# Expert stage and final combine merged into one block, with weight, hidden and PSUM storage reused for the combine

A Trainium2 kernel in raw Bass, reviewed for correctness before it was run.

## The reference

~~~python
import numpy as np
import jax
import jax.numpy as jnp
def _softmax(x, axis=-1):
    return jax.nn.softmax(x, axis=axis)
def _gelu(x):
    return jax.nn.gelu(x, approximate=True)
def _silu(x):
    return jax.nn.silu(x)
def _sigmoid(x):
    return jax.nn.sigmoid(x)
def _layernorm(x, axis=-1, eps=1e-05):
    m = jnp.mean(x, axis=axis, keepdims=True)
    v = jnp.var(x, axis=axis, keepdims=True)
    return (x - m) / jnp.sqrt(v + eps)
def _scatter_add(tgt, idx, src, axis=0):
    return tgt.at[idx].add(src)
def _segment_sum(src, seg, n):
    return jax.ops.segment_sum(src, seg, n)
kernel_name = 'mk_lm_tower_d1_tok_ids1024_r4_8096b7'
def setup_inputs(seed: int=0):
    np.random.seed(seed)
    _w = jnp.asarray
    def _rec_inputs():
        import jax
        import jax.numpy as jnp
        _rk = jax.random.key(seed)
        x = jax.random.randint(jax.random.fold_in(_rk, 1), (32, 128), 0, 64, jnp.int32)
        return x
    x = _rec_inputs()
    def _L0_tok_setup():
        import jax, jax.numpy as jnp
        import numpy as np
        B, S, E, C, H = (8, 256, 256, 64, 16)
        LN_EPS = 1e-05
        key = jax.random.key(seed)
        ks = jax.random.split(key, 12)
        sc = 0.02
        return {'input_seq': jax.random.randint(ks[0], (B, S), 0, C, dtype=jnp.int64), 'emb_W': jax.random.normal(ks[1], (E, C), jnp.float32) * sc, 'emb_b': jax.random.normal(ks[2], (E,), jnp.float32) * sc, 'Wq': jax.random.normal(ks[3], (E, E), jnp.float32) * sc, 'bq': jax.random.normal(ks[4], (E,), jnp.float32) * sc, 'Wk': jax.random.normal(ks[5], (E, E), jnp.float32) * sc, 'bk': jax.random.normal(ks[6], (E,), jnp.float32) * sc, 'Wv': jax.random.normal(ks[7], (E, E), jnp.float32) * sc, 'bv': jax.random.normal(ks[8], (E,), jnp.float32) * sc, 'Wo': jax.random.normal(ks[9], (E, E), jnp.float32) * sc, 'bo': jax.random.normal(ks[10], (E,), jnp.float32) * sc}
    _L0_tok_all = _L0_tok_setup()
    _L0_tok_in = {k: v for k, v in _L0_tok_all.items() if k in ('emb_W', 'emb_b', 'Wq', 'bq', 'Wk', 'bk', 'Wv', 'bv', 'Wo', 'bo')}
    del _L0_tok_all
    def _L0_attn_setup():
        import jax, jax.numpy as jnp
        import numpy as np
        B, S, HID, NH = (8, 1024, 256, 16)
        D = HID // NH
        LN_EPS = 1e-05
        def _l2norm(a):
            n = jnp.sqrt(jnp.sum(a * a, axis=-1, keepdims=True))
            return a / jnp.maximum(n, 1e-12)
        key = jax.random.key(seed)
        ks = jax.random.split(key, 8)
        s = 0.02
        x = jax.random.normal(ks[0], (B, S, HID), jnp.float32)
        Wq = jax.random.normal(ks[1], (HID, NH * D), jnp.float32) * s
        Wk = jax.random.normal(ks[2], (HID, NH * D), jnp.float32) * s
        Wv = jax.random.normal(ks[3], (HID, NH * D), jnp.float32) * s
        Wbeta = jax.random.normal(ks[4], (HID, NH), jnp.float32) * s
        Wg = jax.random.normal(ks[5], (HID, NH * D), jnp.float32) * s
        Wout = jax.random.normal(ks[6], (NH * D, HID), jnp.float32) * s
        ln_g = jnp.ones((NH * D,), jnp.float32)
        ln_b = jnp.zeros((NH * D,), jnp.float32)
        return {'x': x, 'Wq': Wq, 'Wk': Wk, 'Wv': Wv, 'Wbeta': Wbeta, 'Wg': Wg, 'Wout': Wout, 'ln_g': ln_g, 'ln_b': ln_b}
    _L0_attn_all = _L0_attn_setup()
    _L0_attn_in = {k: v for k, v in _L0_attn_all.items() if k in ('Wq', 'Wk', 'Wv', 'Wbeta', 'Wg', 'Wout', 'ln_g', 'ln_b')}
    del _L0_attn_all
    def _L0_ffn_setup():
        import jax, jax.numpy as jnp
        import numpy as np
        B, S, D, E, H, K = (64, 512, 256, 32, 1024, 8)
        key = jax.random.key(seed)
        k0, k1, k2, k3 = jax.random.split(key, 4)
        x = jax.random.normal(k0, (B, S, D), jnp.float32)
        gate_w = jax.random.normal(k1, (E, D), jnp.float32) * (1.0 / np.sqrt(D))
        gate_b = jnp.zeros((E,), jnp.float32)
        w1 = jax.random.normal(k2, (E, D + 1, H), jnp.float32) * (1.0 / np.sqrt(D + 1))
        w2 = jax.random.normal(k3, (E, H + 1, D), jnp.float32) * (1.0 / np.sqrt(H + 1))
        return {'x': x, 'gate_w': gate_w, 'gate_b': gate_b, 'w1': w1, 'w2': w2}
    _L0_ffn_all = _L0_ffn_setup()
    _L0_ffn_in = {k: v for k, v in _L0_ffn_all.items() if k in ('gate_w', 'gate_b', 'w1', 'w2')}
    del _L0_ffn_all
    return {'x': x, 'L0_tok_emb_W': _L0_tok_in['emb_W'], 'L0_tok_emb_b': _L0_tok_in['emb_b'], 'L0_tok_Wq': _L0_tok_in['Wq'], 'L0_tok_bq': _L0_tok_in['bq'], 'L0_tok_Wk': _L0_tok_in['Wk'], 'L0_tok_bk': _L0_tok_in['bk'], 'L0_tok_Wv': _L0_tok_in['Wv'], 'L0_tok_bv': _L0_tok_in['bv'], 'L0_tok_Wo': _L0_tok_in['Wo'], 'L0_tok_bo': _L0_tok_in['bo'], 'L0_attn_Wq': _L0_attn_in['Wq'], 'L0_attn_Wk': _L0_attn_in['Wk'], 'L0_attn_Wv': _L0_attn_in['Wv'], 'L0_attn_Wbeta': _L0_attn_in['Wbeta'], 'L0_attn_Wg': _L0_attn_in['Wg'], 'L0_attn_Wout': _L0_attn_in['Wout'], 'L0_attn_ln_g': _L0_attn_in['ln_g'], 'L0_attn_ln_b': _L0_attn_in['ln_b'], 'L0_ffn_gate_w': _L0_ffn_in['gate_w'], 'L0_ffn_gate_b': _L0_ffn_in['gate_b'], 'L0_ffn_w1': _L0_ffn_in['w1'], 'L0_ffn_w2': _L0_ffn_in['w2']}
def reference(x, L0_tok_emb_W, L0_tok_emb_b, L0_tok_Wq, L0_tok_bq, L0_tok_Wk, L0_tok_bk, L0_tok_Wv, L0_tok_bv, L0_tok_Wo, L0_tok_bo, L0_attn_Wq, L0_attn_Wk, L0_attn_Wv, L0_attn_Wbeta, L0_attn_Wg, L0_attn_Wout, L0_attn_ln_g, L0_attn_ln_b, L0_ffn_gate_w, L0_ffn_gate_b, L0_ffn_w1, L0_ffn_w2):
    import jax
    import jax.numpy as jnp
    def _L0_tok_ref(input_seq, emb_W, emb_b, Wq, bq, Wk, bk, Wv, bv, Wo, bo):
        import jax, jax.numpy as jnp
        import numpy as np
        B, S, E, C, H = (8, 256, 256, 64, 16)
        LN_EPS = 1e-05
        emb = emb_W.T[input_seq] + emb_b
        b, s, e = emb.shape
        d = e // H
        q = (emb @ Wq.T + bq).reshape(b, s, H, d)
        k = (emb @ Wk.T + bk).reshape(b, s, H, d)
        v = (emb @ Wv.T + bv).reshape(b, s, H, d)
        scores = jnp.einsum('bqhd,bkhd->bhqk', q, k) / jnp.sqrt(jnp.float32(d))
        probs = jax.nn.softmax(scores, axis=-1)
        ctx = jnp.einsum('bhqk,bkhd->bqhd', probs, v).reshape(b, s, e)
        attn_out = ctx @ Wo.T + bo
        y = attn_out + emb
        mu = jnp.mean(y, axis=(1, 2), keepdims=True)
        var = jnp.var(y, axis=(1, 2), keepdims=True)
        return (y - mu) / jnp.sqrt(var + LN_EPS)
    def _L0_attn_ref(x, Wq, Wk, Wv, Wbeta, Wg, Wout, ln_g, ln_b):
        import jax, jax.numpy as jnp
        import numpy as np
        B, S, HID, NH = (8, 1024, 256, 16)
        D = HID // NH
        LN_EPS = 1e-05
        def _l2norm(a):
            n = jnp.sqrt(jnp.sum(a * a, axis=-1, keepdims=True))
            return a / jnp.maximum(n, 1e-12)
        b, s, _ = x.shape
        nh = Wbeta.shape[1]
        d = Wq.shape[1] // nh
        q = _l2norm((x @ Wq).reshape(b, s, nh, d))
        k = _l2norm((x @ Wk).reshape(b, s, nh, d))
        v = (x @ Wv).reshape(b, s, nh, d)
        beta = jax.nn.sigmoid(x @ Wbeta)
        qT = jnp.moveaxis(q, 1, 0)
        kT = jnp.moveaxis(k, 1, 0)
        vT = jnp.moveaxis(v, 1, 0)
        bT = jnp.moveaxis(beta, 1, 0)
        state0 = jnp.zeros((b, nh, d, d), x.dtype)
        def step(state, inp):
            qt, kt, vt, bt = inp
            kk = kt[..., :, None] * kt[..., None, :]
            bb = bt[..., None, None]
            state = state * (1.0 - bb * kk) + bb * (vt[..., :, None] * kt[..., None, :])
            out_t = jnp.einsum('bhij,bhj->bhi', state, qt)
            return (state, out_t)
        _, outs = jax.lax.scan(step, state0, (qT, kT, vT, bT))
        out = jnp.moveaxis(outs, 0, 1).reshape(b, s, nh * d)
        mu = jnp.mean(out, axis=-1, keepdims=True)
        var = jnp.mean((out - mu) ** 2, axis=-1, keepdims=True)
        out = (out - mu) / jnp.sqrt(var + LN_EPS) * ln_g + ln_b
        out = out * jax.nn.silu(x @ Wg)
        return out @ Wout
    def _L0_ffn_ref(x, gate_w, gate_b, w1, w2):
        import jax, jax.numpy as jnp
        import numpy as np
        B, S, D, E, H, K = (64, 512, 256, 32, 1024, 8)
        b, s, d = x.shape
        logits = jnp.einsum('bsd,ed->bse', x, gate_w) + gate_b
        probs = jax.nn.softmax(logits, axis=-2)
        vals_t, idx_t = jax.lax.top_k(probs.transpose(0, 2, 1), K)
        vals = vals_t.transpose(0, 2, 1)
        idx = idx_t.transpose(0, 2, 1)
        flat_idx = idx.reshape(b, K * E)
        tok = jnp.take_along_axis(x, flat_idx[:, :, None], axis=1)
        tok = tok.reshape(b, K, E, d)
        merged = jnp.einsum('bked,bke->bed', tok, vals)
        ones = jnp.ones(merged.shape[:-1] + (1,), merged.dtype)
        h = jnp.einsum('bei,eih->beh', jnp.concatenate([merged, ones], -1), w1)
        h = jax.nn.gelu(h, approximate=False)
        o = jnp.einsum('bej,ejo->beo', jnp.concatenate([h, ones], -1), w2)
        out_tok = jnp.einsum('beo,bke->bkeo', o, vals).reshape(b, K * E, d)
        out = jnp.zeros_like(x).at[jnp.arange(b)[:, None], flat_idx].add(out_tok)
        return out
    h = _L0_tok_ref(x, L0_tok_emb_W, L0_tok_emb_b, L0_tok_Wq, L0_tok_bq, L0_tok_Wk, L0_tok_bk, L0_tok_Wv, L0_tok_bv, L0_tok_Wo, L0_tok_bo)
    h = h + _L0_attn_ref(_layernorm(h, axis=-1), L0_attn_Wq, L0_attn_Wk, L0_attn_Wv, L0_attn_Wbeta, L0_attn_Wg, L0_attn_Wout, L0_attn_ln_g, L0_attn_ln_b)
    h = h + _L0_ffn_ref(_layernorm(h, axis=-1), L0_ffn_gate_w, L0_ffn_gate_b, L0_ffn_w1, L0_ffn_w2)
    return h
_drawn_inputs = setup_inputs
def setup_inputs(seed=0):
    import zlib
    import numpy as np
    out = dict(_drawn_inputs(seed))
    spreads = {'L0_attn_ln_g': (1.0, 0.6), 'L0_attn_ln_b': (0.0, 0.8), 'L0_ffn_gate_b': (0.0, 2.0)}
    factors = {'L0_tok_Wq': 200.0,
     'L0_tok_bq': 200.0,
     'L0_tok_Wk': 200.0,
     'L0_tok_bk': 200.0,
     'L0_ffn_gate_w': 8.0,
     'L0_ffn_w1': 8.0,
     'L0_ffn_w2': 8.0}
    for name, (base, spread) in spreads.items():
        noise = np.random.default_rng([zlib.crc32(name.encode()), seed]).standard_normal(out[name].shape)
        drawn = base * np.exp(spread * noise) if base else spread * noise
        out[name] = jnp.asarray(drawn.astype(out[name].dtype))
    for name, factor in factors.items():
        out[name] = (out[name] * factor).astype(out[name].dtype)
    return out
~~~

## The kernel before

This version passed the check below.

Parts that the change does not touch are left out, as marked.

~~~python
import concourse.bass as bass
from concourse import mybir
from contextlib import ExitStack
F32 = mybir.dt.float32
I32 = mybir.dt.int32
ALU = mybir.AluOpType
ACT = mybir.ActivationFunctionType
AX = mybir.AxisListType
P = 128
B, T = 32, 128
E, C = 256, 64
H, D = 16, 16
X, HID, TOPK = 32, 1024, 8
KT = E // P
PAIRS = B // 2
HP = H // 2
GB = P // H
QB = P // X
QUADS = B // QB
NPROJ = 4 * E + H
HT = HID // P
EPS = 1e-5
BIG = 1e30
START = 16
class Chain:
    def __init__(self, eng, sem):
        self.eng, self.sem, self.base, self.k, self.i, self.per, self.first = eng, sem, 0, 0, None, 0, 0
    def value(self):
        if self.i is None:
            return self.base + self.k
        return self.i * self.per + (self.base + self.k - self.first * self.per)
    def link(self, ins):
        self.k += 1
        ins.then_inc(self.sem, 1)
        self.eng.wait_ge(self.sem, self.value())
    def enter(self, i, per, first=0):
        self.base, self.k, self.i, self.per, self.first = self.base + self.k, 0, i, per, first
# ... lines 38 to 40 left out
def tower(nc, a, out):
    with ExitStack() as life:
        sems = {}
        fresh = []
        def sem(name):
            assert name not in sems, name
            sems[name] = life.enter_context(nc.semaphore(name))
            if "chain" not in name:
                fresh.append(sems[name])
            return sems[name]
        def sb(ctx, name, shape, dt=F32, side=None):
            return ctx.enter_context(nc.sbuf_tensor(name, shape, dt, **({"side": side} if side else {})))
        def pb(ctx, name, width):
            return ctx.enter_context(nc.psum_tensor(name, [P, width], F32))
# ... lines 55 to 59 left out
        m["rec_out"] = nc.dram_tensor("rec_out", [B, E, T], F32, kind="Internal").ap()
        m["exp_out"] = nc.dram_tensor("exp_out", [B, X, E], F32, kind="Internal").ap()
        m["ident"] = sb(life, "ident", [P, P])
        m["mhalf"] = sb(life, "mhalf", [P, PAIRS])
        for name, shape in (("w_out", [P, KT, E]), ("lng", [P, E]), ("lnb", [P, E]), ("gw", [X, E]), ("gb", [P, 1])):
            m[name] = sb(life, name, shape)
        tables = life.enter_context(ExitStack())
        m["h_tab"] = sb(tables, "h_tab", [P, PAIRS, E], side="right")
        m["g_tab"] = sb(tables, "g_tab", [P, PAIRS, E], side="right")
# ... lines 69 to 72 left out
        for name, shape in (("cnt", [P, PAIRS]), ("stats6", [P, PAIRS, 6]), ("same_half", [P, P])):
            m[name] = sb(tables, name, shape, side="right")
        with ExitStack() as front:
            token_attention(nc, a, m, sem, lambda n, s, d=F32: sb(front, n, s, d))
        held = life.enter_context(ExitStack())
        m["tab"] = sb(held, "tab", [P, PAIRS, 4, E])
        with ExitStack() as front:
            recurrent_inputs(nc, a, m, sem, lambda n, s, d=F32: sb(front, n, s, d))
        with ExitStack() as mid:
            recurrence(nc, a, m, sem, lambda n, s, d=F32: sb(mid, n, s, d), lambda n, w: pb(mid, n, w))
        held.close()
        for name, shape in (("h2", [P, B, E]), ("picked", [P, QUADS, T]), ("merged", [P, KT, X, B]),
                            ("b1_sb", [X, HID]), ("b2_sb", [X, E])):
            m[name] = sb(life, name, shape)
        weights = life.enter_context(ExitStack())
        m["w1_sb"] = [sb(weights, "w1_sb0", [P, QB, KT, HID])]
        m["w2_sb"] = [sb(weights, "w2_sb0", [P, QB, HT, E])]
        with ExitStack() as mid:
            def replace_tables():
                tables.close()
                m["w1_sb"].append(sb(weights, "w1_sb1", [P, QB, KT, HID], side="right"))
                m["w2_sb"].append(sb(weights, "w2_sb1", [P, QB, HT, E], side="right"))
            recurrent_outputs(nc, a, m, sem, lambda n, s, d=F32: sb(mid, n, s, d), replace_tables)
        with ExitStack() as last:
            experts(nc, a, m, sem, lambda n, s, d=F32: sb(last, n, s, d))
        weights.close()
        combine(nc, m, sem, out)
def row_statistics(nc, ch, six, mean, var, tmp, eps):
    nc.vector.tensor_tensor(tmp, six[:, :, 1], six[:, :, 4], ALU.subtract)
    nc.vector.tensor_tensor(mean, six[:, :, 1], six[:, :, 4], ALU.add)
    ch.link(nc.vector.tensor_tensor(var, six[:, :, 2], six[:, :, 5], ALU.add))
    nc.vector.scalar_tensor_tensor(tmp, tmp, 0.25, tmp, ALU.mult, ALU.mult)
    nc.vector.tensor_scalar(mean, mean, 0.5, None, ALU.mult)
    ch.link(nc.vector.tensor_scalar(var, var, 1.0 / E, eps, ALU.mult, ALU.add))
    return nc.vector.tensor_tensor(var, var, tmp, ALU.add)
def inverse_root(nc, ch, x, y, t):
    ch.link(nc.vector.tensor_scalar(t.bitcast(I32), x.bitcast(I32), 1, None, ALU.logical_shift_right))
    ch.link(nc.vector.tensor_scalar(y.bitcast(I32), t.bitcast(I32), -1.0, float(0x5F3759DF), ALU.mult, ALU.add))
    for _ in range(3):
        ch.link(nc.vector.scalar_tensor_tensor(t, y, -0.5, y, ALU.mult, ALU.mult))
        ch.link(nc.vector.tensor_tensor(t, t, x, ALU.mult))
        ch.link(nc.vector.scalar_tensor_tensor(y, t, 1.5, y, ALU.add, ALU.mult))
def bcast_rows(vec, parts=P):
    return vec.partition_broadcast(parts)
def token_attention(nc, a, m, sem, sb):
    ident, onehot, h_tab = m["ident"], m["onehot"], m["h_tab"]
    emb_w = sb("emb_w", [P, KT, C])
    emb_bc = sb("emb_bc", [P, KT])
# ... lines 121 to 141 left out
    with ExitStack() as ctx:
        ps = [ctx.enter_context(nc.psum_tensor(f"s_ps{i}", [P, 512], F32)) for i in range(8)]
        block = ctx.enter_context(nc.Block())
        ld_w, ld_e, ld_x = sem("ld_w"), sem("ld_e"), sem("ld_x")
        iota_done, masks, mset = sem("iota_done"), sem("masks"), sem("mset")
# ... lines 147 to 149 left out
        vch = sem("v_chain0")
        @block.sync
        def _(sp):
            m["start"](sp)
            for s in range(2):
                src = a["x"].rearrange("(r s) t -> s r t", s=2)[s]
                sp.dma_start(tok[s * C:(s + 1) * C], src.partition_broadcast(C)).then_inc(ld_x, 16)
            for n, w in enumerate(("L0_tok_Wq", "L0_tok_Wk", "L0_tok_Wv", "L0_tok_Wo")):
                sp.dma_start(w_nat[:, n], a[w].rearrange("(k p) i -> p k i", p=P)).then_inc(ld_w, 16)
# ... lines 159 to 178 left out
        def _(pool):
            pch = Chain(pool, sem("p_chain0"))
            pch.link(nc.gpsimd.memset(ident[:], 0.0))
            pch.link(nc.gpsimd.affine_select(out=ident[:], in_=ident[:], compare_op=ALU.not_equal, fill=1.0,
                                             base=0, pattern=[[-1, P]], channel_multiplier=1))
            for s in range(2):
# ... lines 185 to 199 left out
            for s in range(2):
                pch.link(nc.gpsimd.memset(same_half[s * C:(s + 1) * C, s * C:(s + 1) * C], 1.0))
            nc.gpsimd.tensor_tensor(ident64[:], ident[:, 0:C], ident[:, C:P], ALU.add).then_inc(masks, 1)
        @block.vector
        def _(dve):
            ch = Chain(dve, vch)
            dve.wait_ge(ld_e, START + 96)
            for k in range(KT):
                for s in range(2):
                    last = nc.vector.tensor_scalar(emb_t[:, k, s * C:(s + 1) * C], emb_w[:, k], emb_bc[:, k:k + 1],
                                                   None, ALU.add)
            last.then_inc(emb_ok, 1)
            dve.wait_ge(masks, START + 1)
# ... lines 213 to 218 left out
            for k in range(KT):
                last = nc.vector.tensor_scalar(q_t[:, k], ps[4][:, k * P:(k + 1) * P], bqk[:, 0, k:k + 1],
                                               float(D) ** -0.5, ALU.add, ALU.mult)
            last.then_inc(q_ok, 1)
            for k in range(KT):
                ch.link(nc.vector.tensor_scalar(k_t[:, k], ps[4][:, 2 * P + k * C:2 * P + (k + 1) * C],
                                                bqk[:, 1, k:k + 1], None, ALU.add))
            for k in range(KT):
                last = nc.vector.tensor_tensor(k_heads[:, k], k_t[:, k].unsqueeze(1).broadcast_to([P, GB, C]),
                                               col_head[:].unsqueeze(2).broadcast_to([P, GB, C]), ALU.mult)
            last.then_inc(k_ok, 1)
            dve.wait_ge(ln_ok, START + 1)
            ch.link(nc.vector.scalar_tensor_tensor(cnt1[:], absent[:], BIG, cnt1[:], ALU.mult, ALU.add))
            nc.vector.tensor_tensor(log_diag[:], ident64[:].unsqueeze(1).broadcast_to([P, PAIRS, C]),
                                    cnt1[:].unsqueeze(2).broadcast_to([P, PAIRS, C]), ALU.mult).then_inc(c_dg, 1)
            dve.wait_ge(e_tp, START + 1)
            ch.link(nc.vector.tensor_tensor(v_tab[:], ps[5][:, 0:E], bv_b[:], ALU.add))
            half = row_half[:].unsqueeze(1)
            nc.vector.tensor_tensor(v_pair[:, :, 0:2 * D].rearrange("p g (s d) -> p g s d", d=D),
                                    v_tab[:].rearrange("p (g s d) -> p g s d", s=2, d=D),
# ... lines 239 to 278 left out
    with ExitStack() as ctx:
        def sbx(n, s):
            return ctx.enter_context(nc.sbuf_tensor(n, s, F32))
# ... lines 282 to 290 left out
        ps_t = [ctx.enter_context(nc.psum_tensor(f"ps_t{i}", [P, HP * P], F32)) for i in range(2)]
        ps_c = [ctx.enter_context(nc.psum_tensor(f"ps_c{i}", [P, 512], F32)) for i in range(2)]
        ps_y = [ctx.enter_context(nc.psum_tensor(f"ps_y{i}", [P, 512], F32)) for i in range(2)]
        block = ctx.enter_context(nc.Block())
        def par(name):
            return [sem(f"{name}{i}") for i in range(2)]
        lg_ok, ex_ok, pt_mm, pt_ok, cx_mm, cx_ok, ct_mm, ct_ok, y_mm, y_ok = (
            par(n) for n in ("lg_ok", "ex_ok", "pt_mm", "pt_ok", "cx_mm", "cx_ok", "ct_mm", "ct_ok", "y_mm", "y_ok"))
        sc_ok = par("sc_ok")
        TURNS = PAIRS // 2
# ... lines 301 to 312 left out
        def _(dve):
# ... lines 314 to 327 left out
            def output(i, s, r):
# ... lines 329 to 331 left out
                nc.vector.tensor_copy(stats6[:, bass.ds(r, 1)], bn[s][:].unsqueeze(1))
                nc.vector.tensor_copy(h_tab[:, bass.ds(r, 1)], yrow[s][:].unsqueeze(1)).then_inc(y_ok[s], 1)
            def step(t, new=True, older=True):
                if new:
# ... lines 336 to 353 left out
        def _(act):
# ... lines 355 to 359 left out
            def copy_prob(i, s):
                act.wait_ge(pt_mm[s], START + i + 1)
                act.wait_ge(cx_mm[s], START + i)
                nc.scalar.copy(prob_t[s][:].rearrange("p g c -> p (g c)"), ps_t[s][:]).then_inc(pt_ok[s], 1)
            def copy_context(i, s):
                act.wait_ge(ct_mm[s], START + i + 1)
# ... lines 366 to 428 left out
UN = 8
UNITS = PAIRS * UN
TV = 2 * PAIRS
HB = E // KT // D
IB = 4
UT = 2 * IB * T
def recurrent_inputs(nc, a, m, sem, sb):
# ... lines 436 to 449 left out
    with ExitStack() as ctx:
        ps = ctx.enter_context(nc.psum_tensor("st_ps", [P, 2, 512], F32))
# ... lines 452 to 486 left out
    with ExitStack() as ctx:
        def sbx(n, s):
            return ctx.enter_context(nc.sbuf_tensor(n, s, F32))
# ... lines 490 to 498 left out
        ps_x = [ctx.enter_context(nc.psum_tensor(f"ps_x{i}", [P, 512], F32)) for i in range(2)]
        ps_qk = ctx.enter_context(nc.psum_tensor("ps_qk", [P, 2 * E], F32))
        ps_vg = ctx.enter_context(nc.psum_tensor("ps_vg", [P, 2 * E], F32))
        block = ctx.enter_context(nc.Block())
        def par(name):
            return [sem(f"{name}{i}") for i in range(2)]
        x_ok, xt_mm, xt_ok, pj_mm, sq_ok, sg_ok, tb_ok = (
            par(n) for n in ("x_ok", "xt_mm", "xt_ok", "pj_mm", "sq_ok", "sg_ok", "tb_ok"))
        vg_free = par("vg_free")
        TURNS = PAIRS // 2
        @block.vector
        def _(dve):
            ch = Chain(dve, sem("v_chain3"))
            def rows(i, s, r):
                h = h_tab[:, bass.ds(r, 1)]
                ch.link(nc.vector.tensor_scalar(h, h, mean_b[:, bass.ds(r, 1)], rstd_b[:, bass.ds(r, 1)],
# ... lines 515 to 530 left out
            def table(i, s, r):
# ... lines 532 to 535 left out
                nc.vector.tensor_tensor(tab[:, bass.ds(r, 1), 2].rearrange("p o (h d) -> p (o h) d", d=D),
                                        tab[:, bass.ds(r, 1), 1].rearrange("p o (h d) -> p (o h) d", d=D),
                                        beta[s][:].unsqueeze(2).broadcast_to([P, H, D]), ALU.mult).then_inc(tb_ok[s], 1)
            def step(t, new=True, old=True):
                for s in range(2):
# ... lines 541 to 618 left out
def recurrence(nc, a, m, sem, sb, pb):
# ... lines 620 to 633 left out
    TURNS = PAIRS // 2
    with ExitStack() as ctx:
# ... lines 636 to 643 left out
        def _(sp):
            m["start"](sp)
            dst = rec_out.rearrange("(r b) (k m i) t -> r k i m b t", b=2, k=KT, i=IB)
            def store(i, w):
                v = 4 * i + w
                sp.wait_ge(oe_ok, START + v + 1)
# ... lines 650 to 689 left out
        def _(act):
            def statics(i, n):
# ... lines 692 to 695 left out
                nc.scalar.copy(hot[x.s][:].unsqueeze(1), onehot[:, bass.ds(x.pair, 1)])
                nc.scalar.copy(q_st[x.s][:].unsqueeze(1), tab[:, bass.ds(x.pair, 1), 0]).then_inc(st_ok, 1)
            def queries(i, n):
                x = Unit(i, n)
# ... lines 700 to 736 left out
        def _(dve):
            ch = Chain(dve, sem("v_chain4"))
            def tables(i, n, piece):
                x = Unit(i, n)
                which, half = ((0, 0), (1, 0), (0, 1))[piece]
                dve.wait_ge(k_ok, START + x.pair + 1)
                dve.wait_ge(u_mm if which else x_mm, START + x.u - 4)
                out, feat = table_views(m, utab if which else xtab, x, which, half)
                nc.vector.tensor_tensor(out, feat, ps_k[:, x.k * P:(x.k + 1) * P]
# ... lines 746 to 767 left out
        def _(pe):
            def keys(i, n):
                x = Unit(i, n)
                pe.wait_ge(t_dve, START + 3 * x.v)
                nc.tensor.matmul(ps_k[:], ident[:],
                                 tab[:, bass.ds(x.pair, 1), 1].rearrange("p o c -> p (o c)"),
                                 start=True, stop=True).then_inc(k_ok, 1)
            def expand(dst, col, stationary, pos):
                last = None
                for b in range(2):
# ... lines 778 to 798 left out
            def factors(i, n):
                x = Unit(i, n)
                if x.block % 2 == 0:
                    pe.wait_ge(t_dve, START + 3 * x.v + (3 if x.block else 1))
                if x.first:
                    pe.wait_ge(q_ok, START + x.pair + 1)
# ... lines 805 to 838 left out
            for n in range(2 * UN - 2, 2 * UN):
                sums(TURNS - 1, n)
def table_views(m, dst, x, which, half):
    rows = slice(half * D // 2, (half + 1) * D // 2)
    feat = m["tab"][:, bass.ds(x.pair, 1), 2 + which, x.k * P:(x.k + 1) * P].rearrange("p o (h i) -> p i (o h)", i=D)
    return (dst[x.k][:, rows].rearrange("p i (h j) -> p i h j", j=D),
            feat[:, rows].unsqueeze(3).broadcast_to([P, D // 2, HB, D]))
def load_output_constants(eng, a, m, done):
    eng.dma_start(m["w_out"][:], a["L0_attn_Wout"].rearrange("(k p) o -> p k o", p=P)).then_inc(done, 16)
    eng.dma_start(m["lng"][:], bcast_rows(a["L0_attn_ln_g"])).then_inc(done, 16)
    eng.dma_start(m["lnb"][:], bcast_rows(a["L0_attn_ln_b"])).then_inc(done, 16)
    eng.dma_start(m["gw"][:], a["L0_ffn_gate_w"]).then_inc(done, 16)
    for j in range(QB):
        eng.dma_start(m["gb"][j * X:(j + 1) * X], a["L0_ffn_gate_b"].unsqueeze(1)).then_inc(done, 16)
def load_quad(eng, m, i):
    eng.dma_start(m["ao"][:].rearrange("p j k t -> p (j k) t"),
                  m["rec_out"][bass.ds(QB * i, QB)].rearrange("b (k p) t -> p (b k) t", p=P)).then_inc(m["o_ld"], 16)
def recurrent_outputs(nc, a, m, sem, sb, replace_tables):
# ... lines 857 to 882 left out
    with ExitStack() as ctx:
        ps_a = ctx.enter_context(nc.psum_tensor("pq_a", [P, QB, E], F32))
        ps_g = ctx.enter_context(nc.psum_tensor("pq_g", [P, QB, E], F32))
        ps_z = ctx.enter_context(nc.psum_tensor("pq_z", [P, QB, E], F32))
        ps_h = ctx.enter_context(nc.psum_tensor("pq_h", [P, QB, E], F32))
# ... lines 888 to 924 left out
        def scalar_program(act, tail):
# ... lines 926 to 946 left out
            def copy_h2(i):
                for h in range(2):
                    act.wait_ge(o_h, START + 2 * i + h + 1)
                    nc.scalar.copy(h2[:, bass.ds(QB * i + 2 * h, 2)], ps_h[:, 2 * h:2 * h + 2]).then_inc(o_hc, 1)
            def gate_entries(i):
                act.wait_ge(o_gt, START + i)
# ... lines 953 to 986 left out
        def gpsimd_program(pool, tail):
# ... lines 988 to 995 left out
            def keep_picks(i):
                pool.wait_ge(o_pm, START + i + 1)
                nc.gpsimd.tensor_copy(picked[:, bass.ds(i, 1)], pm[:].unsqueeze(1)).then_inc(o_pmc, 1)
            def step(t, new=True, old=True, older=True):
                if new:
# ... lines 1001 to 1017 left out
        def vector_program(dve, tail):
            def statistics(src, n, i):
                for j in range(QB):
                    if n == 1 and j % 2 == 0:
# ... lines 1022 to 1075 left out
            if tail:
                step(QUADS, new=False)
                step(QUADS + 1, new=False, old=False)
                return
            dve.wait_ge(o_w, START + 16 * 8)
            step(0, old=False, older=False)
            step(1, older=False)
            with nc.vector.Fori(2, QUADS) as t:
                ch.enter(t, 2 * 3 + 5, 2)
                step(t)
            ch.leave(QUADS)
        def tensor_head(pe):
            pe.wait_ge(o_w, START + 16 * 8)
            for k in range(KT):
                last = nc.tensor.transpose(ps_z[:, 0, k * X:(k + 1) * X], gw[:, k * P:(k + 1) * P], ident[0:X, 0:X])
            last.then_inc(o_gwt, 1)
            pe.wait_ge(o_gwt_ok, START + 1)
        def tensor_program(pe, tail):
            def transpose_in(i):
                pe.wait_ge(o_ld, START + 16 * i + 16)
                pe.wait_ge(o_zn, START + i)
                for j in range(QB):
                    for k in range(KT):
                        last = nc.tensor.transpose(ps_a[:, j, k * P:(k + 1) * P], ao[:, j, k], ident[:])
                last.then_inc(o_at, 1)
            def gates(i, older):
# ... lines 1102 to 1107 left out
            def transpose_z(i, older):
                pe.wait_ge(o_z, START + i + 1)
                pe.wait_ge(o_xtok, START + older)
                for j in range(QB):
                    for k in range(KT):
                        last = nc.tensor.transpose(ps_z[:, j, k * P:(k + 1) * P], z[:, j, k * P:(k + 1) * P], ident[:])
                last.then_inc(o_zt, 1)
            def residual_and_project(i):
# ... lines 1116 to 1124 left out
            def transpose_x2(i):
                pe.wait_ge(o_x, START + i + 1)
                pe.wait_ge(o_ztok, START + i + 1)
                for j in range(QB):
                    for k in range(KT):
                        last = nc.tensor.transpose(ps_z[:, j, k * P:(k + 1) * P], x2[:, j, k * P:(k + 1) * P], ident[:])
                last.then_inc(o_xt, 1)
            def logits(i):
# ... lines 1133 to 1138 left out
            def merge(i):
                pe.wait_ge(o_pm, START + i + 1)
                nc.tensor.transpose(ps_g[:, 1, 0:P], pm[:], ident[:]).then_inc(o_pt, 1)
                pe.wait_ge(o_ptok, START + i + 1)
                for j in range(QB):
# ... lines 1144 to 1148 left out
            def step(t, new=True, old=True, older=True):
# ... lines 1150 to 1153 left out
                if old:
                    transpose_z(t - 1, t - 1 if older else 0)
                if older:
                    logits(t - 2)
# ... lines 1158 to 1161 left out
                if new:
                    gates(t, t - 1 if older else 0)
            if tail:
                step(QUADS, new=False)
                step(QUADS + 1, new=False, old=False)
                return
            tensor_head(pe)
            step(0, old=False, older=False)
            step(1, older=False)
            with nc.tensor.Fori(2, QUADS) as t:
                step(t)
        for tail in (False, True):
            if tail:
                replace_tables()
            with nc.Block() as block:
                @block.sync
                def _(sp):
                    sync_program(sp, tail)
                @block.scalar
                def _(act):
                    scalar_program(act, tail)
                @block.gpsimd
                def _(pool):
                    gpsimd_program(pool, tail)
                @block.vector
                def _(dve):
                    vector_program(dve, tail)
                @block.tensor
                def _(pe):
                    tensor_program(pe, tail)
def load_bias(eng, a, m, done):
    eng.dma_start(m["b1_sb"][:], a["L0_ffn_w1"][:, E]).then_inc(done, 16)
    eng.dma_start(m["b2_sb"][:], a["L0_ffn_w2"][:, HID]).then_inc(done, 16)
def load_w1(eng, a, x, h, dst, done):
    eng.dma_start(dst[:, :, h],
                  a["L0_ffn_w1"][bass.ds(x, QB), 0:E].rearrange("x (p k) n -> k p x n", k=KT)[h]).then_inc(done[h], 16)
def load_w2(eng, a, x, h, dst, done):
    half = slice(h * HT // 2, (h + 1) * HT // 2)
    eng.dma_start(dst[:, :, half].rearrange("p x n e -> p x (n e)"),
                  a["L0_ffn_w2"][bass.ds(x, QB), 0:HID].rearrange("x (p h n) e -> h p x (n e)", h=2, n=HT // 2)[h])\
        .then_inc(done[h], 16)
def experts(nc, a, m, sem, sb):
    ident, merged, exp_out = m["ident"], m["merged"], m["exp_out"]
    w1, w2, b1, b2, w1_ld, w2_ld = m["w1_sb"], m["w2_sb"], m["b1_sb"], m["b2_sb"], m["w1_ld"], m["w2_ld"]
    mq = [sb(f"mq{s}", [P, KT, QB, B]) for s in range(2)]
    sel = [sb(f"sel{s}", [X, QB, B]) for s in range(2)]
    hg = sb("hg", [P, HID])
    h_t = sb("h_t", [P, HT, P])
    eo = sb("eo", [P, X // QB, E])
    with ExitStack() as ctx:
        ps_1 = [ctx.enter_context(nc.psum_tensor(f"ps_1{s}", [P, HID], F32)) for s in range(2)]
        ps_t = ctx.enter_context(nc.psum_tensor("ps_ht", [P, HT, P], F32))
        ps_2 = [ctx.enter_context(nc.psum_tensor(f"ps_2{s}", [P, 512], F32)) for s in range(2)]
        block = ctx.enter_context(nc.Block())
        mq_ok, gl, ht, htok, eo_ok, eo_st = (
            sem(n) for n in ("mq_ok", "gl", "ht", "htok", "eo_ok", "eo_st"))
        l1, l2 = ([sem(f"{n}{s}") for s in range(2)] for n in ("l1_", "l2_"))
        TURNS = X // QB // 2
        @block.scalar
        def _(act):
            def operands(i, s):
                q = 2 * i + s
                act.wait_ge(l2[s], START + 2 * i)
                nc.scalar.copy(mq[s][:], merged[:, :, bass.ds(QB * q, QB)])
                nc.scalar.copy(sel[s][:], ident[0:X, bass.ds(QB * q, QB)].unsqueeze(2)
                               .broadcast_to([X, QB, B])).then_inc(mq_ok, 1)
            def hidden(i, s):
                act.wait_ge(l1[s], START + 2 * i + 2)
                act.wait_ge(ht, START + 4 * i + 2 * s)
                nc.scalar.activation(hg[:], ps_1[s][:], ACT.Gelu).then_inc(gl, 1)
            operands(0, 0)
            operands(0, 1)
            with nc.scalar.Fori(0, TURNS - 1) as i:
                for s in range(2):
                    hidden(i, s)
                    operands(i + 1, s)
            for s in range(2):
                hidden(TURNS - 1, s)
        @block.sync
        def _(sp):
            m["start"](sp)
            def store(q):
                sp.wait_ge(eo_ok, START + q + 1)
                sp.dma_start(exp_out[:, bass.ds(QB * q, QB)].rearrange("b x e -> x b e"),
                             eo[:, bass.ds(q, 1)].rearrange("p i e -> p (i e)")).then_inc(eo_st, 16)
            def first_weights(i, s):
                for h in range(2):
                    sp.wait_ge(l1[s], START + 2 * i - 1 + h)
                    load_w1(sp, a, QB * (2 * i + s), h, w1[s], w1_ld[s])
            def second_weights(i, s):
                for h in range(2):
                    sp.wait_ge(l2[s], START + 2 * i - 1 + h)
                    load_w2(sp, a, QB * (2 * i + s), h, w2[s], w2_ld[s])
                store(2 * (i - 1) + s)
            first_weights(1, 0)
            with nc.sync.Fori(1, TURNS - 1) as i:
                first_weights(i, 1)
                second_weights(i, 0)
                first_weights(i + 1, 0)
                second_weights(i, 1)
            first_weights(TURNS - 1, 1)
            for s in range(2):
                second_weights(TURNS - 1, s)
            for s in range(2):
                store(2 * (TURNS - 1) + s)
            sp.wait_ge(eo_st, START + 16 * TURNS * 2)
        @block.vector
        def _(dve):
            with nc.vector.Fori(0, TURNS) as i:
                for s in range(2):
                    dve.wait_ge(l2[1 - s], START + 2 * i + 2 * s)
                    for h in range(2):
                        dve.wait_ge(ht, START + 4 * i + 2 * s + h + 1)
                        half = slice(h * HT // 2, (h + 1) * HT // 2)
                        nc.vector.tensor_copy(h_t[:, half], ps_t[:, half]).then_inc(htok, 1)
                    dve.wait_ge(l2[s], START + 2 * i + 2)
                    nc.vector.tensor_copy(eo[:, bass.ds(2 * i + s, 1)], ps_2[s][:, 0:E].unsqueeze(1)).then_inc(eo_ok, 1)
        @block.tensor
        def _(pe):
            def first_layer(i, s):
                pe.wait_ge(mq_ok, START + 2 * i + s + 1)
                pe.wait_ge(gl, START + 2 * i + s - 1)
                for n in range(2):
                    cols = slice(n * 512, (n + 1) * 512)
                    nc.tensor.matmul(ps_1[s][:, cols], sel[s][:].rearrange("x j b -> x (j b)"), b1[:, cols],
                                     start=True, stop=False, skip_group_check=True)
                for k in range(KT):
                    pe.wait_ge(w1_ld[s][k], START + 16 * i + 16)
                    for n in range(2):
                        cols = slice(n * 512, (n + 1) * 512)
                        for j in range(QB):
                            last = nc.tensor.matmul(ps_1[s][j * B:(j + 1) * B, cols], mq[s][:, k, j],
                                                    w1[s][:, j, k, cols], start=False, stop=k == KT - 1,
                                                    skip_group_check=True)
                    last.then_inc(l1[s], 1)
            def transpose_hidden(i, s):
                pe.wait_ge(gl, START + 2 * i + s + 1)
                pe.wait_ge(htok, START + 4 * i + 2 * s)
                for h in range(2):
                    for n in range(h * HT // 2, (h + 1) * HT // 2):
                        last = nc.tensor.transpose(ps_t[:, n], hg[:].rearrange("q (p n) -> q n p", n=HT)[:, n], ident[:])
                    last.then_inc(ht, 1)
            def second_layer(i, s):
                pe.wait_ge(eo_ok, START + 2 * i + s)
                nc.tensor.matmul(ps_2[s][:, 0:E], sel[s][:].rearrange("x j b -> x (j b)"), b2[:],
                                 start=True, stop=False, skip_group_check=True)
                for n in range(HT):
                    if n % (HT // 2) == 0:
                        pe.wait_ge(w2_ld[s][n // (HT // 2)], START + 16 * i + 16)
                        pe.wait_ge(htok, START + 4 * i + 2 * s + n // (HT // 2) + 1)
                    for j in range(QB):
                        last = nc.tensor.matmul(ps_2[s][j * B:(j + 1) * B, 0:E], h_t[:, n, j * B:(j + 1) * B],
                                                w2[s][:, j, n], start=False, stop=n == HT - 1, skip_group_check=True)
                    if n % (HT // 2) == HT // 2 - 1:
                        last.then_inc(l2[s], 1)
            pe.wait_ge(m["wbias"], START + 32)
            first_layer(0, 0)
            first_layer(0, 1)
            transpose_hidden(0, 0)
            second_layer(0, 0)
            with nc.tensor.Fori(1, TURNS) as i:
                first_layer(i, 0)
                transpose_hidden(i - 1, 1)
                second_layer(i - 1, 1)
                first_layer(i, 1)
                transpose_hidden(i, 0)
                second_layer(i, 0)
            transpose_hidden(TURNS - 1, 1)
            second_layer(TURNS - 1, 1)
def combine(nc, m, sem, out):
    h2, picked, exp_out = m["h2"], m["picked"], m["exp_out"]
    with ExitStack() as ctx:
        def sbx(n, s):
            return ctx.enter_context(nc.sbuf_tensor(n, s, F32))
        oq = sbx("oq", [P, QUADS, E])
        res = [sbx(f"res{s}", [P, QB, E]) for s in range(2)]
        ps_o = [ctx.enter_context(nc.psum_tensor(f"ps_fo{j}", [P, 512], F32)) for j in range(QB)]
        ps_o2 = [ctx.enter_context(nc.psum_tensor(f"ps_go{j}", [P, 512], F32)) for j in range(QB)]
        psx = [ps_o, ps_o2]
        block = ctx.enter_context(nc.Block())
        def par(name):
            return [sem(f"{name}{i}") for i in range(2)]
        f_mm, f_add, f_out = (par(n) for n in ("z_mm", "z_add", "z_out"))
        f_ld = sem("z_ld")
        TURNS = QUADS // 2
        @block.sync
        def _(sp):
            m["start"](sp)
            src = exp_out.rearrange("(q j) x e -> (j x) q e", j=QB)
            for h in range(2):
                quads = slice(h * QUADS // 2, (h + 1) * QUADS // 2)
                sp.dma_start(oq[:, quads], src[:, quads]).then_inc(f_ld, 16)
                sp.wait_ge(f_ld, START + 16 * (h + 1))
        @block.tensor
        def _(pe):
            for q in range(QUADS):
                i, s = divmod(q, 2)
                if q % (QUADS // 2) == 0:
                    pe.wait_ge(f_ld, START + (32 if q else 16))
                pe.wait_ge(f_add[s], START + i)
                for j in range(QB):
                    rows = slice(j * X, (j + 1) * X)
                    last = nc.tensor.matmul(psx[s][j][:, 0:E], picked[rows, q], oq[rows, q], start=True, stop=True)
                last.then_inc(f_mm[s], 1)
        @block.vector
        def _(dve):
            with nc.vector.Fori(0, TURNS) as i:
                for s in range(2):
                    dve.wait_ge(f_mm[s], START + i + 1)
                    dve.wait_ge(f_out[s], START + 16 * i)
                    for j in range(QB):
                        last = nc.vector.tensor_tensor(res[s][:, bass.ds(j, 1)], psx[s][j][:, 0:E].unsqueeze(1),
                                                       h2[:, bass.ds(2 * QB * i + QB * s + j, 1)], ALU.add)
                    last.then_inc(f_add[s], 1)
        @block.scalar
        def _(act):
            dst = out.rearrange("(q j) t e -> q t j e", j=QB)
            with nc.scalar.Fori(0, TURNS) as i:
                for s in range(2):
                    act.wait_ge(f_add[s], START + i + 1)
                    act.dma_start(dst[bass.ds(2 * i + s, 1)].rearrange("q t j e -> (q t) j e"), res[s][:])\
                        .then_inc(f_out[s], 16)
            for s in range(2):
                act.wait_ge(f_out[s], START + 16 * TURNS)
_INS = ["x", "L0_tok_emb_W", "L0_tok_emb_b", "L0_tok_Wq", "L0_tok_bq", "L0_tok_Wk", "L0_tok_bk", "L0_tok_Wv",
        "L0_tok_bv", "L0_tok_Wo", "L0_tok_bo", "L0_attn_Wq", "L0_attn_Wk", "L0_attn_Wv", "L0_attn_Wbeta",
        "L0_attn_Wg", "L0_attn_Wout", "L0_attn_ln_g", "L0_attn_ln_b", "L0_ffn_gate_w", "L0_ffn_gate_b",
        "L0_ffn_w1", "L0_ffn_w2"]
def kernel(**inputs):
    import numpy as _np
    import concourse.bacc as _bacc
    from concourse import mybir as _mybir
    from concourse.bass_utils import run_bass_kernel_spmd as _run
    nc = _bacc.Bacc("TRN2", target_bir_lowering=False, num_devices=1)
    arrays, args = {}, {}
    for name in _INS:
        v = _np.ascontiguousarray(inputs[name])
        arrays[f"in_{name}"] = v
        args[name] = nc.dram_tensor(f"in_{name}", v.shape, _mybir.dt.from_np(v.dtype), kind="ExternalInput").ap()
    out = nc.dram_tensor("out_dram", (B, T, E), _mybir.dt.float32, kind="ExternalOutput").ap()
    tower(nc, args, out)
    r = _run(nc, [arrays], core_ids=[0])
    return r.results[0]["out_dram"]
~~~

## The change

The separate combine stage is folded into the expert block, so the gather of expert outputs, the combine matmuls, the residual add and the output stores need no second block or start-up. Expert rows are read back from `exp_out` in three pieces as their stores land, so most of that traffic overlaps the last two expert quads. The gathered rows and six result tiles live in the first expert weight buffer once it has been read for the last time. The last two result tiles use `hg` and `h_t`, and PSUM becomes two four-bank tensors that serve both phases.

~~~diff
--- before.py
+++ after.py
@@ -93,11 +93,9 @@
                 m["w1_sb"].append(sb(weights, "w1_sb1", [P, QB, KT, HID], side="right"))
                 m["w2_sb"].append(sb(weights, "w2_sb1", [P, QB, HT, E], side="right"))
             recurrent_outputs(nc, a, m, sem, lambda n, s, d=F32: sb(mid, n, s, d), replace_tables)
         with ExitStack() as last:
-            experts(nc, a, m, sem, lambda n, s, d=F32: sb(last, n, s, d))
-        weights.close()
-        combine(nc, m, sem, out)
+            experts_and_output(nc, a, m, sem, lambda n, s, d=F32: sb(last, n, s, d), out)
 def row_statistics(nc, ch, six, mean, var, tmp, eps):
     nc.vector.tensor_tensor(tmp, six[:, :, 1], six[:, :, 4], ALU.subtract)
     nc.vector.tensor_tensor(mean, six[:, :, 1], six[:, :, 4], ALU.add)
     ch.link(nc.vector.tensor_tensor(var, six[:, :, 2], six[:, :, 5], ALU.add))
@@ -1199,25 +1197,35 @@
     half = slice(h * HT // 2, (h + 1) * HT // 2)
     eng.dma_start(dst[:, :, half].rearrange("p x n e -> p x (n e)"),
                   a["L0_ffn_w2"][bass.ds(x, QB), 0:HID].rearrange("x (p h n) e -> h p x (n e)", h=2, n=HT // 2)[h])\
         .then_inc(done[h], 16)
-def experts(nc, a, m, sem, sb):
-    ident, merged, exp_out = m["ident"], m["merged"], m["exp_out"]
+def experts_and_output(nc, a, m, sem, sb, out):
+    ident, merged, exp_out, h2, picked = m["ident"], m["merged"], m["exp_out"], m["h2"], m["picked"]
     w1, w2, b1, b2, w1_ld, w2_ld = m["w1_sb"], m["w2_sb"], m["b1_sb"], m["b2_sb"], m["w1_ld"], m["w2_ld"]
     mq = [sb(f"mq{s}", [P, KT, QB, B]) for s in range(2)]
     sel = [sb(f"sel{s}", [X, QB, B]) for s in range(2)]
     hg = sb("hg", [P, HID])
     h_t = sb("h_t", [P, HT, P])
     eo = sb("eo", [P, X // QB, E])
+    spare = w1[0][:].rearrange("p j k n -> p (j k n)")
+    oq = spare[:, 0:QUADS * E].rearrange("p (q e) -> p q e", e=E)
+    res = [spare[:, (n + 2) * QB * E:(n + 3) * QB * E].rearrange("p (j e) -> p j e", e=E) for n in range(QUADS - 2)]
+    res += [hg[:].rearrange("p (j e) -> p j e", e=E), h_t[:].rearrange("p n c -> p (n c)").rearrange("p (j e) -> p j e", e=E)]
     with ExitStack() as ctx:
-        ps_1 = [ctx.enter_context(nc.psum_tensor(f"ps_1{s}", [P, HID], F32)) for s in range(2)]
-        ps_t = ctx.enter_context(nc.psum_tensor("ps_ht", [P, HT, P], F32))
-        ps_2 = [ctx.enter_context(nc.psum_tensor(f"ps_2{s}", [P, 512], F32)) for s in range(2)]
+        bank = [ctx.enter_context(nc.psum_tensor(f"ps_e{s}", [P, QB, 512], F32)) for s in range(2)]
+        ps_1 = [bank[0][:, 2 * s:2 * s + 2].rearrange("p b n -> p (b n)") for s in range(2)]
+        ps_t = bank[1][:, 0:2].rearrange("p b (n c) -> p (b n) c", c=P)
+        ps_2 = [bank[1][:, 2 + s] for s in range(2)]
         block = ctx.enter_context(nc.Block())
-        mq_ok, gl, ht, htok, eo_ok, eo_st = (
-            sem(n) for n in ("mq_ok", "gl", "ht", "htok", "eo_ok", "eo_st"))
+        mq_ok, gl, ht, htok, eo_ok, eo_st, eo_st6, eo_st7, oq_ld, f_mm, f_add, f_out = (
+            sem(n) for n in ("mq_ok", "gl", "ht", "htok", "eo_ok", "eo_st", "eo_st6", "eo_st7", "oq_ld", "f_mm",
+                             "f_add", "f_out"))
         l1, l2 = ([sem(f"{n}{s}") for s in range(2)] for n in ("l1_", "l2_"))
         TURNS = X // QB // 2
+        def load_results(eng, lo, hi, batches):
+            src = exp_out.rearrange("(q j) x e -> j x q e", j=QB)
+            for j in batches:
+                eng.dma_start(oq[j * X + lo:j * X + hi], src[j][lo:hi]).then_inc(oq_ld, 16)
         @block.scalar
         def _(act):
             def operands(i, s):
                 q = 2 * i + s
@@ -1227,33 +1235,40 @@
                                .broadcast_to([X, QB, B])).then_inc(mq_ok, 1)
             def hidden(i, s):
                 act.wait_ge(l1[s], START + 2 * i + 2)
                 act.wait_ge(ht, START + 4 * i + 2 * s)
-                nc.scalar.activation(hg[:], ps_1[s][:], ACT.Gelu).then_inc(gl, 1)
+                nc.scalar.activation(hg[:], ps_1[s], ACT.Gelu).then_inc(gl, 1)
             operands(0, 0)
             operands(0, 1)
             with nc.scalar.Fori(0, TURNS - 1) as i:
                 for s in range(2):
                     hidden(i, s)
                     operands(i + 1, s)
             for s in range(2):
                 hidden(TURNS - 1, s)
+            act.wait_ge(eo_st7, START + 16)
+            load_results(act, X - QB, X, (2, 3))
+            dst = out.rearrange("(q j) t e -> q t j e", j=QB)
+            for q in range(QUADS):
+                act.wait_ge(f_add, START + q + 1)
+                act.dma_start(dst[q], res[q]).then_inc(f_out, 16)
+            act.wait_ge(f_out, START + 16 * QUADS)
         @block.sync
         def _(sp):
             m["start"](sp)
-            def store(q):
+            def store(q, done):
                 sp.wait_ge(eo_ok, START + q + 1)
                 sp.dma_start(exp_out[:, bass.ds(QB * q, QB)].rearrange("b x e -> x b e"),
-                             eo[:, bass.ds(q, 1)].rearrange("p i e -> p (i e)")).then_inc(eo_st, 16)
+                             eo[:, bass.ds(q, 1)].rearrange("p i e -> p (i e)")).then_inc(done, 16)
             def first_weights(i, s):
                 for h in range(2):
                     sp.wait_ge(l1[s], START + 2 * i - 1 + h)
                     load_w1(sp, a, QB * (2 * i + s), h, w1[s], w1_ld[s])
             def second_weights(i, s):
                 for h in range(2):
                     sp.wait_ge(l2[s], START + 2 * i - 1 + h)
                     load_w2(sp, a, QB * (2 * i + s), h, w2[s], w2_ld[s])
-                store(2 * (i - 1) + s)
+                store(2 * (i - 1) + s, eo_st)
             first_weights(1, 0)
             with nc.sync.Fori(1, TURNS - 1) as i:
                 first_weights(i, 1)
                 second_weights(i, 0)
@@ -1261,11 +1276,17 @@
                 second_weights(i, 1)
             first_weights(TURNS - 1, 1)
             for s in range(2):
                 second_weights(TURNS - 1, s)
-            for s in range(2):
-                store(2 * (TURNS - 1) + s)
-            sp.wait_ge(eo_st, START + 16 * TURNS * 2)
+            sp.wait_ge(l1[0], START + 2 * TURNS)
+            sp.wait_ge(eo_st, START + 16 * (QUADS - 2))
+            load_results(sp, 0, X - 2 * QB, range(QB))
+            store(QUADS - 2, eo_st6)
+            sp.wait_ge(eo_st6, START + 16)
+            load_results(sp, X - 2 * QB, X - QB, range(QB))
+            store(QUADS - 1, eo_st7)
+            sp.wait_ge(eo_st7, START + 16)
+            load_results(sp, X - QB, X, (0, 1))
         @block.vector
         def _(dve):
             with nc.vector.Fori(0, TURNS) as i:
                 for s in range(2):
@@ -1275,8 +1296,12 @@
                         half = slice(h * HT // 2, (h + 1) * HT // 2)
                         nc.vector.tensor_copy(h_t[:, half], ps_t[:, half]).then_inc(htok, 1)
                     dve.wait_ge(l2[s], START + 2 * i + 2)
                     nc.vector.tensor_copy(eo[:, bass.ds(2 * i + s, 1)], ps_2[s][:, 0:E].unsqueeze(1)).then_inc(eo_ok, 1)
+            for q in range(QUADS):
+                dve.wait_ge(f_mm, START + q + 1)
+                nc.vector.tensor_tensor(res[q], bank[q % 2][:, :, 0:E], h2[:, QB * q:QB * q + QB], ALU.add)\
+                    .then_inc(f_add, 1)
         @block.tensor
         def _(pe):
             def first_layer(i, s):
                 pe.wait_ge(mq_ok, START + 2 * i + s + 1)
@@ -1327,63 +1352,16 @@
                 transpose_hidden(i, 0)
                 second_layer(i, 0)
             transpose_hidden(TURNS - 1, 1)
             second_layer(TURNS - 1, 1)
-def combine(nc, m, sem, out):
-    h2, picked, exp_out = m["h2"], m["picked"], m["exp_out"]
-    with ExitStack() as ctx:
-        def sbx(n, s):
-            return ctx.enter_context(nc.sbuf_tensor(n, s, F32))
-        oq = sbx("oq", [P, QUADS, E])
-        res = [sbx(f"res{s}", [P, QB, E]) for s in range(2)]
-        ps_o = [ctx.enter_context(nc.psum_tensor(f"ps_fo{j}", [P, 512], F32)) for j in range(QB)]
-        ps_o2 = [ctx.enter_context(nc.psum_tensor(f"ps_go{j}", [P, 512], F32)) for j in range(QB)]
-        psx = [ps_o, ps_o2]
-        block = ctx.enter_context(nc.Block())
-        def par(name):
-            return [sem(f"{name}{i}") for i in range(2)]
-        f_mm, f_add, f_out = (par(n) for n in ("z_mm", "z_add", "z_out"))
-        f_ld = sem("z_ld")
-        TURNS = QUADS // 2
-        @block.sync
-        def _(sp):
-            m["start"](sp)
-            src = exp_out.rearrange("(q j) x e -> (j x) q e", j=QB)
-            for h in range(2):
-                quads = slice(h * QUADS // 2, (h + 1) * QUADS // 2)
-                sp.dma_start(oq[:, quads], src[:, quads]).then_inc(f_ld, 16)
-                sp.wait_ge(f_ld, START + 16 * (h + 1))
-        @block.tensor
-        def _(pe):
+            pe.wait_ge(oq_ld, START + 16 * 12)
             for q in range(QUADS):
-                i, s = divmod(q, 2)
-                if q % (QUADS // 2) == 0:
-                    pe.wait_ge(f_ld, START + (32 if q else 16))
-                pe.wait_ge(f_add[s], START + i)
+                if q >= 2:
+                    pe.wait_ge(f_add, START + q - 1)
                 for j in range(QB):
                     rows = slice(j * X, (j + 1) * X)
-                    last = nc.tensor.matmul(psx[s][j][:, 0:E], picked[rows, q], oq[rows, q], start=True, stop=True)
-                last.then_inc(f_mm[s], 1)
-        @block.vector
-        def _(dve):
-            with nc.vector.Fori(0, TURNS) as i:
-                for s in range(2):
-                    dve.wait_ge(f_mm[s], START + i + 1)
-                    dve.wait_ge(f_out[s], START + 16 * i)
-                    for j in range(QB):
-                        last = nc.vector.tensor_tensor(res[s][:, bass.ds(j, 1)], psx[s][j][:, 0:E].unsqueeze(1),
-                                                       h2[:, bass.ds(2 * QB * i + QB * s + j, 1)], ALU.add)
-                    last.then_inc(f_add[s], 1)
-        @block.scalar
-        def _(act):
-            dst = out.rearrange("(q j) t e -> q t j e", j=QB)
-            with nc.scalar.Fori(0, TURNS) as i:
-                for s in range(2):
-                    act.wait_ge(f_add[s], START + i + 1)
-                    act.dma_start(dst[bass.ds(2 * i + s, 1)].rearrange("q t j e -> (q t) j e"), res[s][:])\
-                        .then_inc(f_out[s], 16)
-            for s in range(2):
-                act.wait_ge(f_out[s], START + 16 * TURNS)
+                    last = nc.tensor.matmul(bank[q % 2][:, j, 0:E], picked[rows, q], oq[rows, q], start=True, stop=True)
+                last.then_inc(f_mm, 1)
 _INS = ["x", "L0_tok_emb_W", "L0_tok_emb_b", "L0_tok_Wq", "L0_tok_bq", "L0_tok_Wk", "L0_tok_bk", "L0_tok_Wv",
         "L0_tok_bv", "L0_tok_Wo", "L0_tok_bo", "L0_attn_Wq", "L0_attn_Wk", "L0_attn_Wv", "L0_attn_Wbeta",
         "L0_attn_Wg", "L0_attn_Wout", "L0_attn_ln_g", "L0_attn_ln_b", "L0_ffn_gate_w", "L0_ffn_gate_b",
         "L0_ffn_w1", "L0_ffn_w2"]
~~~

## The check

The check is the build for the chip, then a run in the instruction-level simulator with its race detector on. The run must end, and the outputs must be finite and agree with the reference within bounds. The ways it can end:

A. it passes
B. a data race: two accesses to the same memory (SBUF, PSUM or DRAM) that nothing orders, a PSUM bank conflict among them
C. a semaphore race: a wait that different increments can meet, or an increment or clear that is not ordered with a wait and can change what the wait sees
D. deadlock or hang: instructions wait on each other for ever, whether the build finds the cycle, the simulator stops, or the run times out
E. NaN or inf turns up in an output or on the way
F. wrong values: finite, but they differ from the reference by more than the check allows
G. a read of memory that was never written or still holds another tile's data, or an access out of bounds
H. the build refuses the kernel: no space, an operand or instruction that the hardware rules do not allow, or a check of the builder such as low-precision accumulation
I. the chip stops the program with an error

## The review, before the run

Constants: QUADS = 8, QB = 4, TURNS = 4, E = 256. `w1[0]` holds 8192 floats per partition.

**Reuse of `w1[0]` (`spare`).**
- `oq` takes columns 0–2047. `res[0..5]` take 2048–8191 in steps of 1024, an exact fit without overlap.
- `l1[0]` rises by 2 per turn, so `sp.wait_ge(l1[0], START + 2 * TURNS)` means all 8 increments, the last read of `w1[0]`. The last weight load into it is `first_weights(3, 0)`, which the tensor engine awaited before those reads.
- The Activation queue's loads are also safe. `hidden(3, 0)` waited for `l1[0]` at START + 8, and `eo_st7` carries the order again.
- The vector engine writes `res[q]` only after `f_mm`. The tensor engine raises that after its `w1[0]` reads and after the `oq_ld` wait.

**`hg` and `h_t` as `res[6]`, `res[7]`.** Their last readers are `transpose_hidden(3, 1)` and `second_layer(3, 1)`. Both precede every `f_mm` increment in tensor program order.

**DRAM round trip through `exp_out`.**
- `store(0..5)` come from `second_weights` with i = 1..3, giving six increments of 16. `START + 16 * (QUADS - 2)` is all of them, and rows x = 0–23 are then read.
- `store(6)` and `store(7)` have semaphores of their own. Each is awaited before rows 24–27 and 28–31 are read.
- Loads of x < 24 can overlap `store(6)`, but the bytes are disjoint.

**`oq` coverage and count.** The loads number 4 + 4 + 2 (SP) + 2 (ACT) = 12, matching `START + 16 * 12`. No subset of increments can meet that wait. Partitions j·32 + 0..31 are all written for every j, with no overlap. `oq[j*X + x, q, e] = exp_out[4q + j, x, e]` is the old layout.

**PSUM.** Two `[P, 4, 512]` tensors fill exactly eight banks. The views `ps_1`, `ps_t` and `ps_2` keep the old bank boundaries.
- q = 0 overwrites both `ps_1` areas. `transpose_hidden(3, 1)` waited for `gl` at START + 8, so every Gelu read is done.
- q = 1 overwrites `ps_t`, and `second_layer(3, 1)` waited for `htok` at START + 16.
- q = 1 also overwrites `ps_2[0]`. Its last copy is the seventh `eo_ok`, awaited as START + 7.
- `ps_2[1]` is the least direct case, because the tensor engine never waits for the eighth `eo_ok` itself. The order runs through `store(7)`, `eo_st7`, the last loads and `oq_ld`, which is a complete chain.
- For q ≥ 2, `pe.wait_ge(f_add, START + q - 1)` means add q − 2 has finished with `bank[q % 2]`. Adds and matmuls then use different banks.
- Each matmul writes 256 columns of one bank with `start=True`. The four row groups use four different banks.
- The add reads one PSUM operand over four banks, plus SBUF `h2`. The PSUM skill page allows only one PSUM tensor input on VectorE, and this respects it.

**Deadlock.** SP needs `l1[0]` = START + 8 before its last two stores, but all weights those steps need were issued earlier. `eo_ok` 7 and 8 depend on no later SP load. The tensor engine waits for `oq_ld`, SP and ACT wait for stores of finished quads, and no cycle closes. ACT ends on `f_out` at START + 128, the total of eight stores.

**Start-up.** All new semaphores are created before `m["start"](sp)`, so they join `fresh`. The total falls by one. No result tile is reused, so no wait on output stores is needed between adds.

**Lifetimes.** Without `weights.close()` the weight tensors unwind with `life`, in last-in-first-out order. No extra SBUF is allocated.

**Numerics.** The products, dtype and add are the same as before.

**Least trust.** The names `f_mm`, `f_add`, `f_out` and `ps_e0/1` could meet names in the omitted parts, and `sem` asserts uniqueness for the semaphores among them. Combine matmuls without `skip_group_check` now also share tensors with groups that set it. Those groups end with `stop` on all four quadrants, and it is likely that nothing stays open.

Chances: A 87%, B 4%, C 1%, D 1%, E 0.5%, F 1%, G 1%, H 4%, I 0.5%.

Forecast: A.

## The result

The version passed the check. It also gave the right result on a Trainium2 chip.

## Which parts matter

Each of these was run through the same check:

- the change without its part at lines 1231 to 1240 (from `nc.scalar.activation(hg[:], ps_1[s][:], ACT.Gelu).then_inc(gl, 1)`) of the kernel before: deadlocked ("DeadlockException: Deadlock detected! / simulate(): machine quiescent with 48 timeline(s) still parked — deadlock: /   core 0 I-4836: parked on SemWait { wait: SyncWait { sync_type: semaphore, id: 231, ant_name: Some("f_mm"), wait_mode: sem_ge_imm, wait_value: Some(17), wait_reg: None }, receive_overhead_ns: 7 }")
- the change without its part at lines 1279 to 1385 (from `@block.tensor`) of the kernel before: deadlocked ("DeadlockException: Deadlock detected! / simulate(): machine quiescent with 5 timeline(s) still parked — deadlock: /   core 0 I-4615: parked on SemWait { wait: SyncWait { sync_type: semaphore, id: 232, ant_name: Some("f_add"), wait_mode: sem_ge_imm, wait_value: Some(17), wait_reg: None }, receive_overhead_ns: 4 }")

## Why

The version passed the check and gave the right result on a Trainium2 chip. The reasons below come from reading the code. The two runs with a part left out are consistent with the waits at two handoffs.

**Loads into `w1[0]` during the last expert work.** `oq` is the front of `w1[0]`, and its first loads can start before the last expert quads finish.
- `sp.wait_ge(l1[0], START + 2 * TURNS)` stands at START + 8. `first_layer` raises `l1[0]` once per k, twice per turn, so 8 means the last read of `w1[0]`.
- `START + 16 * (QUADS - 2)` on `eo_st` gives nearly the same order. It implies `second_layer(2, 1)`, which the tensor engine issues after `first_layer(3, 0)`.
- The choice of buffer matters. With `spare` on `w1[1]` and the same waits, `first_layer(3, 1)` could still be reading when the first loads land (not run).

**DRAM read-back.** Stores 0 to 5 give 96 on `eo_st` before rows 0–23 are read. Rows 24–27 follow the wait on `eo_st6`, and rows 28–31 follow `eo_st7`. Reading a row group before its store's wait could fetch old bytes from `exp_out` (not run).

**The twelve loads.** SP issues 4 + 4 + 2 and ACT issues 2, so `pe.wait_ge(oq_ld, START + 16 * 12)` needs all of them. A smaller count could be met with rows still missing (not run).

The first run with a part left out removed ACT's tail, and with it two loads.
- The tensor engine's `oq_ld` wait stands before all its combine matmuls, and the last of each four raises `f_mm`.
- The vector engine's `dve.wait_ge(f_mm, START + q + 1)` follows its expert loop and is 17 at q = 0.
- `oq_ld` could then reach only START + 160, below START + 192. The printed waiter is `f_mm` at 17, so the vector engine waits for the tensor engine. That the tensor engine is held at `oq_ld` is read from the code.

**The add and the stores.** The second run removed the vector adds and the combine matmuls.
- ACT's `act.wait_ge(f_add, START + q + 1)` stands after its last loads and is 17 at q = 0.
- The only increments of `f_add` were in the removed adds. The printed waiter is `f_add` at 17.

**PSUM reuse.**
- The tensor engine already waited for `gl` START + 8, `htok` START + 16 and `eo_ok` START + 7 in its last expert steps. That covers `ps_1`, `ps_t` and `ps_2[0]`.
- For `ps_2[1]` the chain is longer: `store(7)` waits for `eo_ok` START + 8, then come `eo_st7`, the last loads and `oq_ld`. If the tensor engine waited only for the early loads, q = 1 could overwrite `ps_2[1]` before its copy (not run).
- `pe.wait_ge(f_add, START + q - 1)` releases `bank[q % 2]` after add q − 2. One less would let a matmul meet that add in the same banks (not run).
- Each j writes its own bank through `bank[q % 2][:, j, 0:E]`. The four matmuls use different row groups, and the Trainium skill ("PSUM — Partial Sum Buffer") says different row tiles may not write one bank at the same time.

**Result tiles.** All eight are distinct. `res[6]` and `res[7]` are `hg` and `h_t`, whose last readers are issued before the first combine matmul. No add therefore waits on `f_out`.

**Not settled.** No run removed a single wait, so which of the overlapping guards are needed is not shown. The start-up through `m["start"]` is left out, and only one of the 48 and one of the 5 parked timelines are printed.

## On a chip

A simulator pass alone leaves open how the twelve loads and the store-then-load steps on `exp_out` behave under real DMA timing; the Trainium skill ("DMA: Bandwidth & Descriptors") says only a full semaphore count means the data has landed, and the code waits for full totals. The reported chip run gave the right result, but nothing shown says how many runs or inputs that covers.

## The review in hindsight

The forecast was right. The deciding step was tracing each reused area to its last reader by number. It named `ps_2[1]` as "the least direct case, because the tensor engine never waits for the eighth `eo_ok` itself" and then closed it through `store(7)`, `eo_st7`, the last loads and `oq_ld`.

Its count of loads, "4 + 4 + 2 (SP) + 2 (ACT) = 12", fits the first run with a part left out, which deadlocked with ACT's two loads gone. Its "no cycle closes" held in the full version.

The two doubts listed under least trust, name clashes and missing `skip_group_check`, did not come up in this check. The review credits the `l1[0]` wait alone for SP's early loads and does not note that the `eo_st` wait implies much the same order. That is an omission, not an error.

## What to carry to other kernels

When two stages are merged and the second reuses the first's buffers, find the last reader of each reused area and follow the chain of waits to the new writer, even where it passes through a store, a DRAM load and another queue. When loads on several queues share one semaphore, add up the increments of all queues against the wait: with ACT's tail and its two of twelve loads left out, the simulator deadlocked. When loads begin before the old stage ends, check that their buffer's last reader comes early enough in the old stage's order and that a wait before the loads covers it.
